# A change to a kernel

A Trainium2 kernel in raw Bass. Each change is traced through the code before it is run; then its result is given, and at the end why.

## The inputs

The reference program's inputs, by name, type and shape:

~~~text
x: float32 [16, 1024, 64]
adj: int32 [1024, 1024]
L0_gnn_W: float32 [64, 64]
L0_gnn_a: float32 [128, 1]
L1_gnn_w0: float32 [1, 1]
L1_gnn_b0: float32 [1]
L1_gnn_wa: float32 [64]
L1_gnn_ba: float32 [64]
L2_gnn_W: float32 [64, 64]
L2_gnn_a: float32 [128, 1]
L3_gnn_Wh: float32 [4, 64, 64]
L3_gnn_bh: float32 [4, 64]
L3_gnn_Wo: float32 [64, 256]
L3_gnn_bo: float32 [64]
L3_gnn_gamma: float32 [64]
L3_gnn_beta: float32 [64]
~~~

## The kernel

This version passes the check below. Parts that the changes do not touch are left out, as marked.

~~~python
from contextlib import ExitStack
import concourse.bass as bass
from concourse import mybir
F32 = mybir.dt.float32
F32R = mybir.dt.float32r
I32 = mybir.dt.int32
ALU = mybir.AluOpType
ACT = mybir.ActivationFunctionType
AX = mybir.AxisListType
BATCH, NODES, DIM = 16, 1024, 64
P = 128
TILES = NODES // P
# ... lines 13 to 18 stand in the diff
COLS = 2
SIDE = P // COLS
SLOPE = 0.2
EPS = 1e-5
INV_SQRT2 = 0.7071067811865476
def wait(engine, semaphore, count):
    if not isinstance(count, int) or count > 0:
        engine.wait_ge(semaphore, count)
def over_nodes(column):
    return column.unsqueeze(2).to_broadcast([P, TILES, DIM])
# ... lines 29 to 32 left out
class Memory:
# ... lines 34 to 37 left out
    def sbuf(self, name, shape, dtype=F32):
        return self.stack.enter_context(self.nc.sbuf_tensor(f"{self.stage}_{name}", shape, dtype))
    def psum(self, name, shape=(P, NODES), dtype=F32):
        return self.stack.enter_context(self.nc.psum_tensor(f"{self.stage}_{name}", list(shape), dtype))
# ... lines 42 to 48 left out
class LayerNorm:
# ... lines 50 to 67 left out
    def mean(self, dve, n):
        dve.wait_ge(self.y_ready, n)
        dve.tensor_reduce(self.sums[:, :], self.y[:, :, :], AX.X, ALU.add).then_inc(self.sums_ready, 1)
        dve.wait_ge(self.sums_ready, n)
        dve.tensor_scalar(self.minus_mean[:, :], self.sums[:, :], -1.0 / DIM, None, ALU.mult)\
           .then_inc(self.mean_ready, 1)
# ... lines 74 to 80 left out
    def variance(self, dve, n):
        dve.wait_ge(self.squares_ready, n)
        dve.tensor_reduce(self.sum_squares[:, :], self.squares[:, :, :], AX.X, ALU.add)\
           .then_inc(self.sum_squares_ready, 1)
        dve.wait_ge(self.sum_squares_ready, n)
        dve.tensor_scalar(self.variances[:, :], self.sum_squares[:, :], 1.0 / DIM, EPS, ALU.mult, ALU.add)\
           .then_inc(self.variance_ready, 1)
# ... lines 88 to 91 left out
class NodeNorm:
    def __init__(self, mem, name, exponent):
# ... lines 94 to 99 left out
        self.variances = mem.sbuf(f"{name}_variances", [P, TILES])
        self.rstd = mem.sbuf(f"{name}_rstd", [P, TILES])
        self.offset = mem.sbuf(f"{name}_offset", [P, TILES])
        self.y_ready = mem.semaphore(f"{name}_y_ready")
        self.sums_ready = mem.semaphore(f"{name}_sums_ready")
        self.mean_ready = mem.semaphore(f"{name}_mean_ready")
        self.sum_squares_ready = mem.semaphore(f"{name}_sum_squares_ready")
# ... lines 107 to 115 stand in the diff
    def sum_up_squares(self, act, n):
        act.wait_ge(self.mean_ready, n)
# ... lines 118 to 120 left out
    def variance(self, dve, n):
        dve.wait_ge(self.sum_squares_ready, TILES * n)
        dve.tensor_scalar(self.variances[:, :], self.sum_squares[:, :], 1.0 / DIM, EPS, ALU.mult, ALU.add)\
           .then_inc(self.variance_ready, 1)
# ... lines 125 to 131 left out
    def write(self, act, n, x, x_written):
        act.wait_ge(self.offset_ready, n)
        for t in range(TILES):
            act.activation(x[:, t, :], self.y[n % 2][:, t, :], ACT.Identity, bias=self.offset[:, t:t + 1],
                           scale=self.rstd[:, t:t + 1]).then_inc(x_written, 1)
def setup(nc, ins, keep):
    with ExitStack() as stack:
        mem = Memory(nc, stack, "setup")
# ... lines 140 to 145 stand in the diff
        consts, masked, turned_full, copied, degree_ready, empty_ready = (
            mem.semaphore(n) for n in ("consts", "masked", "turned_full", "copied", "degree_ready", "empty_ready"))
        adj_v = ins["adj"].rearrange("(t p) j -> p t j", p=P)
        with nc.Block() as block:
# ... lines 150 to 155 left out
            def _(pool):
                pool.memset(keep.ident[:, :], 0.0).then_inc(consts, 1)
                pool.memset(keep.minus_half[:, :], -0.5).then_inc(consts, 1)
# ... lines 159 to 165 stand in the diff
            def _(dve):
# ... lines 167 to 177 stand in the diff
                        pe.wait_ge(copied, i - 1)
                    for j in range(TILES):
                        last = pe.transpose(turned[i % 2][:, j * P:(j + 1) * P], rows[:, i, j * P:(j + 1) * P],
                                            keep.ident[:, :])
# ... lines 182 to 196 left out
def additive_layer(nc, stage, keep, w_in, a_in, x_in=None):
    with ExitStack() as stack:
        mem = Memory(nc, stack, stage)
        sb, sem = mem.sbuf, mem.semaphore
        RING = 4
        PAIRS = TILES // 2
        w = sb("w", [P, DIM])
        w_turned = sb("w_turned", [DIM, 2, DIM])
        a_cols = sb("a_cols", [DIM, 2])
        a_wide = sb("a_wide", [DIM, P + 1])
        w_aug = sb("w_aug", [P, AUG])
        w_wide = sb("w_wide", [P, P])
        x_turned = sb("x_turned", [P, HALF])
        hidden = sb("hidden", [P, TILES, AUG])
        tile_top = sb("tile_top", [P, 1])
# ... lines 212 to 221 stand in the diff
        weights = [sb(f"weights{k}", [P, NODES]) for k in range(RING)]
        recip = sb("recip", [P, TILES])
        mixed = sb("mixed", [P, TILES, DIM])
        negated = sb("negated", [P, TILES, DIM])
        expd = sb("expd", [P, TILES, DIM])
# ... lines 227 to 236 stand in the diff
        x_full, x_ready, tile_top_ready, s1_full, hidden_full, hidden_ready = (
            sem(n) for n in ("x_full", "x_ready", "tile_top_ready", "s1_full", "hidden_full", "hidden_ready"))
        turned_top_full, minus_top_ready, pair_ready, tops_full, top_ready, below_ready, gain_ready, low_ready, above_ready, row_ready = (
            sem(n) for n in ("turned_top_full", "minus_top_ready", "pair_ready", "tops_full", "top_ready",
                             "below_ready", "gain_ready", "low_ready",
                             "above_ready", "row_ready"))
        values_ready, total_full, mean_row_ready = (sem(n) for n in ("values_ready", "total_full", "mean_row_ready"))
        weights_ready, weights_used = sem("weights_ready"), sem("weights_used")
# ... lines 245 to 251 stand in the diff
        def by_tile(psum, a, b):
            return psum[:, :].rearrange("p (t c) -> p t c", c=WIDE)[:, :, a:b]
        with nc.Block() as block:
# ... lines 255 to 263 left out
            def _(pool):
                for s in range(2):
                    pool.memset(values[s][:, :, AUG:WIDE], 0.0).then_inc(empty_tile, 1)
                    pool.memset(mean_row[s][:, :], 0.0).then_inc(empty_tile, 1)
                pool.wait_ge(empty_tile, 4)
                for s in range(2):
                    pool.memset(mean_row[s][0:1, DIM:AUG], 1.0).then_inc(empty_tile, 1)
# ... lines 271 to 279 stand in the diff
                    pool.tensor_tensor(norm.y[(b + 1) % 2][:, :, :], elu[:, :, :], keep.x[:, b, :, :], ALU.add)\
                        .then_inc(norm.y_ready, 1)
                scale_values(0, 0)
                for b in range(BATCH):
                    if b > 1:
                        norm.inverse_deviation(pool, b - 1)
# ... lines 286 to 293 left out
            def _(dve):
                dve.wait_ge(loaded, 64)
                dve.tensor_copy(a_wide[:, 0:1], a_cols[:, 1:2]).then_inc(w_ready, 1)
                dve.tensor_copy(a_wide[:, 1:1 + P], a_cols[:, 0:1].to_broadcast([DIM, P])).then_inc(w_ready, 1)
                dve.wait_ge(w_full, 1)
                for half in range(2):
# ... lines 300 to 328 stand in the diff
                    dve.reciprocal(recip[:, :].unsqueeze(2), by_tile(ps_out, DIM, AUG)).then_inc(recip_ready, 1)
                    dve.wait_ge(recip_ready, b + 1)
                    wait(dve, negated_ready, b)
                    dve.tensor_tensor(mixed[:, :, :], by_tile(ps_out, 0, DIM), over_nodes(recip[:, :]), ALU.mult)\
# ... lines 333 to 337 left out
                def step(b, s):
                    ahead = b + 1 < BATCH
                    weigh(b, s, 0)
# ... lines 341 to 365 stand in the diff
                    step(b, b % 2)
# ... lines 367 to 372 stand in the diff
            def _(act):
                def copy_x(b):
                    act.wait_ge(x_full, b + 1)
                    act.activation(x_turned[:, :], ps_x[:, 0:HALF], ACT.Copy, accum_out=x_sum[b % 2][:, :])\
                       .then_inc(x_ready, 1)
# ... lines 378 to 390 stand in the diff
                    act.wait_ge(hidden_ready, b + 1)
                    act.activation(below[:, :], hidden[:, :, DIM:AUG].rearrange("p t c -> p (t c)"), ACT.Identity,
# ... lines 393 to 406 stand in the diff
                    act.wait_ge(negated_ready, b + 1)
                    wait(act, elu_ready, b)
                    act.activation(expd[:, :, :], negated[:, :, :], ACT.Exp, scale=-1.0).then_inc(expd_ready, 1)
                def step(b, s):
                    ahead = b + 1 < BATCH
                    if ahead:
                        copy_hidden(b + 1)
# ... lines 414 to 425 stand in the diff
                copy_hidden(0)
                copy_mean(0)
                factors(0, 0)
                copy_x(1)
                for b in range(BATCH):
                    step(b, b % 2)
                norm.write(act, BATCH - 1, keep.x[:, BATCH - 2, :, :], x_written)
                exp_of_negative(BATCH - 1)
                norm.sum_up_squares(act, BATCH)
                norm.write(act, BATCH, keep.x[:, BATCH - 1, :, :], x_written)
                act.wait_ge(x_written, TILES * BATCH)
            @block.tensor
            def _(pe):
# ... lines 439 to 445 stand in the diff
                pe.wait_ge(keep.first_x_loaded, 16)
                def turn_x(b):
                    if b == 2:
                        pe.wait_ge(keep.x_loaded, 16)
                    wait(pe, hidden_ready, b)
                    for k in range(PAIRS):
                        last = pe.transpose(ps_x[:, k * P:(k + 1) * P],
# ... lines 453 to 483 stand in the diff
                    for i in range(TILES):
                        for c in range(COLS):
                            at = i * P + c * SIDE
                            pe.matmul(ps_out[c * SIDE:(c + 1) * SIDE, i * WIDE:i * WIDE + AUG],
                                      keep.empty[:, at:at + SIDE].bitcast(F32), mean_row[b % 2][:, :],
# ... lines 489 to 495 stand in the diff
                            part = slice(c * SIDE, (c + 1) * SIDE)
                            last = pe.matmul(ps_out[part, i * WIDE:i * WIDE + AUG],
                                             weights[t % RING][:, i * P + c * SIDE:i * P + (c + 1) * SIDE],
                                             values[s][:, t, 0:AUG], start=False,
                                             stop=(t == TILES - 1),
                                             skip_group_check=True)
                    last.then_inc(weights_used, 1)
                def step(b, s):
# ... lines 504 to 522 stand in the diff
                for b in range(BATCH):
                    step(b, b % 2)
def dot_layer(nc, stage, keep, ins, out):
    with ExitStack() as stack:
        mem = Memory(nc, stack, stage)
        sb, sem = mem.sbuf, mem.semaphore
        RING = 4
        PAIRS = HEADS // 2
# ... lines 531 to 549 left out
        ones = sb("ones", [P, P], F32R)
# ... lines 551 to 568 left out
        weights = [sb(f"weights{k}", [P, NODES]) for k in range(RING)]
# ... lines 570 to 578 left out
        ps_out = mem.psum("ps_out")
# ... lines 580 to 592 left out
        scores_full, exp_ready, weights_ready, weights_used = (
            sem(n) for n in ("scores_full", "exp_ready", "weights_ready", "weights_used"))
# ... lines 595 to 597 left out
        def rows(h):
            return slice(h * DIM, (h + 1) * DIM)
# ... lines 600 to 631 left out
        with nc.Block() as block:
            @block.sync
            def _(sp):
# ... lines 635 to 638 left out
                for k, name in enumerate(("L3_gnn_bo", "L3_gnn_gamma", "L3_gnn_beta")):
                    sp.dma_start(rows_in[:, k, :], ins[name].unsqueeze(0).to_broadcast([P, DIM])).then_inc(loaded, 16)
# ... lines 641 to 665 left out
            def _(pool):
# ... lines 667 to 672 left out
                pool.memset(ones[:, :].bitcast(F32), 1.0).then_inc(set_up, 1)
# ... lines 674 to 676 left out
                for h in range(HALVES):
                    pool.memset(minus_sum[rows(h), h * DIM:h * DIM + 1].bitcast(F32), -1.0).then_inc(set_up, 1)
                    pool.memset(select[h * DIM:h * DIM + 1, h:h + 1], 1.0).then_inc(set_up, 1)
                pool.wait_ge(loaded, 16 * LOADS)
                def stage_x(b, s, used):
                    pool.wait_ge(set_up, SET_UP)
                    wait(pool, weights_used, used)
                    pool.tensor_copy(x_stage[s][:, :, :, 1:DIM], keep.x[:, b, :, 1:DIM].unsqueeze(2)
                                     .to_broadcast([P, TILES, 2, DIM - 1])).then_inc(staged, 1)
# ... lines 686 to 720 left out
                def write_x(n):
# ... lines 722 to 724 left out
                    pool.tensor_tensor(keep.x[:, n - 1, :, :], outer.centred[:, :, :], over_nodes(outer.rstd[:, :]),
                                       ALU.mult).then_inc(x_written, 1)
# ... lines 727 to 1014 left out
            def _(pe):
                pe.wait_ge(twice_ready, 5)
                pe.wait_ge(loaded, 16 * LOADS)
                for h in range(HEADS):
                    part = rows(h % 2)
# ... lines 1020 to 1031 left out
                def turn_x(b, s):
                    pe.wait_ge(staged, b + 1)
                    for t in range(TILES):
                        last = pe.transpose(ps_prep[:, chunk(t)], x_stage[s][:, t, :, :].rearrange("p k c -> p (k c)"),
                                            keep.ident[:, :])
                        if t % PER_BANK == PER_BANK - 1:
                            last.then_inc(x_full, 1)
# ... lines 1039 to 1064 left out
                def make_heads(b, pair):
                    pe.wait_ge(head_recip_ready, PAIRS * b + pair + 1)
# ... lines 1067 to 1085 left out
                def scores_heads(st, after_heads):
                    if st.t == 0:
                        pe.wait_ge(g_low_ready, PAIRS * st.b + st.phase + 1)
# ... lines 1089 to 1126 left out
                def multiply_heads(st):
# ... lines 1128 to 1134 left out
                    for g in range(2):
                        pe.wait_ge(weights_ready, st.item + g + 1)
# ... lines 1137 to 1140 left out
                        last.then_inc(weights_used, 1)
                def multiply_second(q, slot, n, p, wait_out):
# ... lines 1143 to 1145 left out
                    for u in range(2):
                        t = 2 * p + u
                        pe.wait_ge(weights_ready, 2 * q + u + 1)
# ... lines 1149 to 1154 left out
                        last.then_inc(weights_used, 1)
# ... lines 1156 to 1161 left out
                def jobs(st):
                    at, ended, b, s = st.name, st.has_ended, st.b, st.s
                    if at == ("s0" if ended else "s1") and not st.first:
                        pe.wait_ge(g_low_ready, PAIRS * b + 1)
# ... lines 1166 to 1172 left out
                    if at == "s5":
                        pe.wait_ge(g_low_ready, PAIRS * b + 1)
# ... lines 1175 to 1178 left out
                    if at == "r0" and not st.first:
                        pe.wait_ge(g_low_ready, PAIRS * b + 2)
# ... lines 1181 to 1183 left out
                    if at == ("r0" if st.first else "r2") and not st.last:
                        pe.wait_ge(g_low_ready, PAIRS * b + 2)
# ... lines 1186 to 1195 left out
                    if at == ("r5" if st.first else "r4"):
                        if st.first:
                            pe.wait_ge(g_low_ready, PAIRS + 1)
# ... lines 1199 to 1237 left out
def feature_layer(nc, stage, keep, ins):
    with ExitStack() as stack:
        mem = Memory(nc, stack, stage)
        sb, sem = mem.sbuf, mem.semaphore
        BOTH = 2 * DIM
        HALVES = 2
# ... lines 1244 to 1251 left out
        feat = [sb(f"feat{k}", [P, TILES, DIM]) for k in range(2)]
        product = [sb(f"product{k}", [P, TILES, DIM]) for k in range(2)]
        tile_top = sb("tile_top", [P, DIM])
        top = sb("top", [DIM, 1])
        top_biased = sb("top_biased", [DIM, 1])
        top_square = sb("top_square", [DIM, DIM])
# ... lines 1258 to 1264 stand in the diff
        nearly_one = sb("nearly_one", [P, TILES, DIM])
        minus_mixed = sb("minus_mixed", [P, TILES, DIM])
        mixed = sb("mixed", [P, TILES, DIM])
        norm = LayerNorm(mem, "norm", keep.minus_half)
        ps_top = mem.psum("ps_top", (P, HALF))
        ps_wide = mem.psum("ps_wide", (P, HALF))
        ps_total = mem.psum("ps_total", (P, HALF))
        ps_out = [mem.psum(f"ps_out{k}", (P, HALF)) for k in range(HALVES)]
# ... lines 1273 to 1276 left out
        feat_ready, product_ready, tile_top_ready, top_full, top_ready, biased_ready, square_ready, wide_full = (
            sem(n) for n in ("feat_ready", "product_ready", "tile_top_ready", "top_full", "top_ready",
# ... lines 1279 to 1281 left out
        total_full, count_ready, totals_ready, totals_low_ready = (
            sem(n) for n in ("total_full", "count_ready", "totals_ready", "totals_low_ready"))
        out_full, turned_ready, back_full, logs_ready, near_ready, one_ready, minus_ready, mixed_ready, x_written = (
            sem(n) for n in ("out_full", "turned_ready", "back_full", "logs_ready", "near_ready", "one_ready",
# ... lines 1286 to 1288 left out
        def half_nodes(h):
            return slice(h * HALF, (h + 1) * HALF)
# ... lines 1291 to 1297 left out
        def has(b):
            return 0 <= b < BATCH
        with nc.Block() as block:
            @block.sync
            def _(sp):
                sp.dma_start(scalars[:, 0:1], ins["L1_gnn_w0"].to_broadcast([P, 1])).then_inc(loaded, 16)
                sp.dma_start(scalars[:, 1:2], ins["L1_gnn_b0"].unsqueeze(0).to_broadcast([P, 1]))\
                  .then_inc(loaded, 16)
                sp.dma_start(factor_row[:, :], ins["L1_gnn_wa"].unsqueeze(0).to_broadcast([P, DIM]))\
                  .then_inc(loaded, 16)
                sp.dma_start(bias_col[:, :], ins["L1_gnn_ba"].unsqueeze(1)).then_inc(loaded, 16)
# ... lines 1309 to 1318 stand in the diff
                    pool.wait_ge(soft_ready, b + 1)
                    wait(pool, total_full, b - 1)
                    pool.tensor_tensor(feat[s][:, :, :], positive[s][:, :, :], soft[s][:, :, :], ALU.add)\
# ... lines 1322 to 1331 left out
                def residual(b):
                    pool.wait_ge(mixed_ready, HALVES * (b + 1))
                    pool.tensor_tensor(norm.y[:, :, :], mixed[:, :, :], keep.x[:, b, :, :], ALU.add)\
                        .then_inc(norm.y_ready, 1)
                def write_x(b):
                    pool.wait_ge(norm.rstd_ready, b + 1)
                    pool.tensor_tensor(keep.x[:, b, :, :], norm.centred[:, :, :], over_nodes(norm.rstd[:, :]),
                                       ALU.mult).then_inc(x_written, 1)
# ... lines 1340 to 1357 left out
            def _(dve):
                dve.wait_ge(loaded, 64)
                dve.wait_ge(count_ready, 4)
                dve.tensor_scalar(scalars[:, 2:3], scalars[:, 0:1], INV_SQRT2, None, ALU.mult)\
                   .then_inc(scale_ready, 1)
                def find_tile_top(b, s):
                    dve.wait_ge(product_ready, b + 1)
                    dve.tensor_reduce(tile_top[:, :], product[s][:, :, :].rearrange("p t d -> p d t"), AX.X, ALU.max)\
                       .then_inc(tile_top_ready, 1)
                def find_top(b):
                    dve.wait_ge(top_full, b + 1)
                    dve.tensor_reduce(top[:, :], ps_top[0:DIM, 0:P], AX.X, ALU.max).then_inc(top_ready, 1)
                    dve.wait_ge(top_ready, b + 1)
                    wait(dve, square_ready, b)
                    dve.tensor_scalar(top_biased[:, :], top[:, :], bias_col[:, 0:1], bias_col[:, 0:1], ALU.add,
                                      ALU.subtract).then_inc(biased_ready, 1)
                def shift(b, s):
                    dve.wait_ge(wide_full, b + 1)
                    wait(dve, exp_ready, b)
                    dve.tensor_tensor(shifted[:, :, :], product[s][:, :, :], over_tiles(ps_wide[:, 0:DIM]), ALU.subtract)\
                       .then_inc(shifted_ready, 1)
                def split(b, s):
                    dve.wait_ge(exact_ready, b + 1)
                    dve.wait_ge(high_ready, 2 * (b + 1))
                    dve.tensor_tensor(parts[s][:, :, 1, :], exact[:, :, :], parts[s][:, :, 0, :].bitcast(F32),
                                      ALU.subtract).then_inc(rest_ready, 1)
                def divide(b, h):
# ... lines 1385 to 1389 left out
                    dve.scalar_tensor_tensor(out=minus_mixed[:, nodes, :], in0=values_of(h), scalar=-1.0,
                                             in1=near[:, nodes, :], op0=ALU.mult, op1=ALU.mult).then_inc(minus_ready, 1)
                    dve.wait_ge(one_ready, HALVES * b + h + 1)
                    dve.wait_ge(minus_ready, HALVES * b + h + 1)
                    wait(dve, norm.y_ready, b)
                    dve.scalar_tensor_tensor(out=mixed[:, nodes, :], in0=nearly_one[:, nodes, :], scalar=2.0,
                                             in1=minus_mixed[:, nodes, :], op0=ALU.subtract, op1=ALU.mult)\
                       .then_inc(mixed_ready, 1)
# ... lines 1398 to 1415 stand in the diff
                        find_tile_top(b + 2, s)
                    if has(b):
                        divide(b, 0)
                    if has(b - 1):
                        norm.mean(dve, b)
                find_tile_top(0, 0)
# ... lines 1422 to 1428 left out
            def _(act):
                act.preload_act_table_set("natural_log_exp_and_others")
                act.wait_ge(scale_ready, 1)
                act.wait_ge(count_ready, 4)
                def softplus(b, s):
                    act.activation(scaled[:, :, :], keep.x[:, b, :, :], ACT.Abs, bias=scalars[:, 1:2],
                                   scale=scalars[:, 2:3]).then_inc(scaled_ready, 1)
                    act.wait_ge(scaled_ready, b + 1)
                    wait(act, feat_ready, b - 1)
                    act.activation(decayed[:, :, :], scaled[:, :, :], ACT.Exp, scale=-1.0).then_inc(decayed_ready, 1)
                    act.activation(positive[s][:, :, :], keep.x[:, b, :, :], ACT.Relu, bias=scalars[:, 1:2],
                                   scale=scalars[:, 2:3]).then_inc(positive_ready, 1)
                    act.wait_ge(decayed_ready, b + 1)
                    act.activation(soft[s][:, :, :], decayed[:, :, :], ACT.Ln, bias=1.0).then_inc(soft_ready, 1)
                def square_top(b):
                    act.wait_ge(biased_ready, b + 1)
                    wait(act, wide_full, b)
                    act.activation(top_square[:, :], keep.ident[0:DIM, 0:DIM], ACT.Copy, scale=top_biased[:, 0:1])\
                       .then_inc(square_ready, 1)
                def exp(b):
                    act.wait_ge(shifted_ready, b + 1)
                    wait(act, rest_ready, b)
                    act.activation(exact[:, :, DIM:BOTH], shifted[:, :, :], ACT.Exp).then_inc(exp_ready, 1)
                def round_weights(b, s):
                    act.wait_ge(exp_ready, b + 1)
                    wait(act, out_full, HALVES * (b - 1))
                    act.activation(parts[s][:, :, 0, DIM:BOTH], exact[:, :, DIM:BOTH], ACT.Copy).then_inc(high_ready, 1)
                def round_products(b, s):
                    act.wait_ge(exact_ready, b + 1)
                    act.activation(parts[s][:, :, 0, 0:DIM], exact[:, :, 0:DIM], ACT.Copy).then_inc(high_ready, 1)
# ... lines 1459 to 1465 stand in the diff
                    act.activation(turned[:, half_nodes(h)], ps_out[h][:, :], ACT.Copy).then_inc(turned_ready, 1)
                def invert(b, h):
# ... lines 1468 to 1471 left out
                    wait(act, minus_ready, HALVES * (b - 1) + h + 1)
                    act.activation(near[:, nodes, :], logs[:, nodes, :], ACT.Exp, scale=-1.0).then_inc(near_ready, 1)
# ... lines 1474 to 1491 stand in the diff
                        copy_turned(b, 0)
                        invert(b, 0)
                softplus(0, 0)
                square_top(0)
                exp(0)
                round_weights(0, 0)
# ... lines 1498 to 1502 left out
            def _(pe):
                def turn_top(b):
                    pe.wait_ge(tile_top_ready, b + 1)
                    wait(pe, top_ready, b)
                    pe.matmul(ps_top[0:DIM, 0:P], tile_top[:, :], keep.ident[:, :], start=True, stop=True)\
                      .then_inc(top_full, 1)
                def spread_top(b):
                    pe.wait_ge(square_ready, b + 1)
                    wait(pe, shifted_ready, b)
                    pe.matmul(ps_wide[:, 0:DIM], keep.ones[0:DIM, :], top_square[:, :], start=True, stop=True)\
                      .then_inc(wide_full, 1)
                def sum_up(b, s):
# ... lines 1515 to 1521 stand in the diff
                    if h == 0:
                        pe.wait_ge(rest_ready, b + 1)
                    wait(pe, turned_ready, HALVES * (b - 1) + h + 1)
                    for t in range(HALF_TILES):
                        for part in range(2):
                            pe.matmul(ps_out[h][:, :], parts[s][:, t, part, :], keep.mask[:, t, half_nodes(h)],
                                      start=(t == 0 and part == 0), stop=False)
                def multiply_last(b, s, h):
                    for t in range(HALF_TILES, TILES):
                        for part in range(2):
# ... lines 1532 to 1541 stand in the diff
                    for n in range(HALF_TILES):
                        last = pe.transpose(ps_back[h][:, n * P:(n + 1) * P],
# ... lines 1544 to 1560 stand in the diff
                        turn_back(b, 0)
                        multiply_last(b, s, 1)
                turn_top(0)
                spread_top(0)
                sum_up(0, 0)
# ... lines 1566 to 1571 left out
        self.mask = mem.sbuf("mask", [P, TILES, NODES], F32R)
        self.empty = mem.sbuf("empty", [P, NODES], F32R)
        self.ident = mem.sbuf("ident", [P, P])
        self.ones = mem.sbuf("ones", [P, P])
# ... lines 1576 to 1578 left out
        keep = Keep(Memory(nc, stack, "keep"))
# ... lines 1580 to 1600 left out
~~~

## The check

Each version is built for the chip and then run in the instruction-level simulator with its race detector on. The run must end, and the outputs must be finite and agree with the reference within bounds. A version can fail by a data race, a semaphore race, a deadlock, NaN or inf, wrong values, a read of memory that it has not written, or a refusal by the build. The simulator fills memory that was never written with NaN and refuses most reads of bytes that still belong to an earlier tile.

## Change 1, to the kernel above

~~~diff
--- before.py
+++ after.py
@@ -13,6 +13,7 @@
 HALF = 512
 HALVES = NODES // HALF
 PER_BANK = TILES // HALVES
+LOW = 32
 HEADS = 4
 AUG = DIM + 1
 WIDE = 128
@@ -107,9 +108,10 @@
         self.variance_ready = mem.semaphore(f"{name}_variance_ready")
         self.rstd_ready = mem.semaphore(f"{name}_rstd_ready")
         self.offset_ready = mem.semaphore(f"{name}_offset_ready")
-    def mean(self, dve, n):
+    def add_up(self, dve, n):
         dve.wait_ge(self.y_ready, n)
         dve.tensor_reduce(self.sums[:, :], self.y[n % 2][:, :, :], AX.X, ALU.add).then_inc(self.sums_ready, 1)
+    def mean(self, dve, n):
         dve.wait_ge(self.sums_ready, n)
         dve.tensor_scalar(self.minus_mean[:, :], self.sums[:, :], -1.0 / DIM, None, ALU.mult)\
            .then_inc(self.mean_ready, 1)
@@ -140,6 +142,7 @@
         adj = mem.sbuf("adj", [P, TILES, NODES], I32)
         rows = mem.sbuf("rows", [P, TILES, NODES])
         ones = mem.sbuf("ones", [P, P], F32R)
+        row_used = mem.sbuf("row_used", [P, 1])
         degree = mem.psum("degree")
         turned = [mem.psum(f"turned{k}") for k in range(2)]
         loaded = [mem.semaphore(f"loaded{t}") for t in range(TILES)]
@@ -159,7 +162,11 @@
                 pool.memset(ones[:, :].bitcast(F32), 1.0).then_inc(consts, 1)
                 pool.memset(keep.ones[:, :], 1.0).then_inc(consts, 1)
                 pool.memset(keep.x[:, BATCH, :, :], 0.0).then_inc(consts, 1)
-                pool.wait_ge(consts, 5)
+                pool.memset(row_used[:, :], 0.0).then_inc(consts, 1)
+                pool.wait_ge(consts, 6)
+                for row in (0, LOW):
+                    pool.memset(row_used[row:row + 1, :], 1.0).then_inc(consts, 1)
+                pool.wait_ge(consts, 8)
                 pool.affine_select(out=keep.ident[:, :], in_=keep.ident[:, :], compare_op=ALU.not_equal, fill=1.0,
                                    base=0, pattern=[[-1, P]], channel_multiplier=1).then_inc(consts, 1)
             @block.vector
@@ -167,11 +174,13 @@
                 for t in range(TILES):
                     dve.wait_ge(loaded[t], 16)
                     dve.tensor_scalar(rows[:, t, :], adj[:, t, :], 0.0, None, ALU.is_gt).then_inc(masked, 1)
+                dve.wait_ge(consts, 9)
                 dve.wait_ge(degree_ready, 1)
-                dve.tensor_scalar(keep.empty[:, :], degree[:, :], 0.0, None, ALU.is_equal).then_inc(empty_ready, 1)
+                dve.tensor_scalar(keep.empty[:, :], degree[:, :], 0.0, row_used[:, 0:1], ALU.is_equal, ALU.mult)\
+                   .then_inc(empty_ready, 1)
             @block.tensor
             def _(pe):
-                pe.wait_ge(consts, 6)
+                pe.wait_ge(consts, 9)
                 for i in range(TILES):
                     pe.wait_ge(masked, i + 1)
                     if i >= 2:
@@ -212,10 +221,8 @@
         top_pair = sb("top_pair", [1, 2])
         tops = sb("tops", [P, 2])
         below = sb("below", [P, TILES])
-        low = sb("low", [P, TILES])
         gain = [sb(f"gain{k}", [P, TILES]) for k in range(2)]
         above = sb("above", [P, NODES])
-        row = [sb(f"row{k}", [P, NODES]) for k in range(2)]
         values = [sb(f"values{k}", [P, TILES, WIDE]) for k in range(2)]
         x_sum = [sb(f"x_sum{k}", [P, 1]) for k in range(2)]
         mean_row = [sb(f"mean_row{k}", [P, AUG]) for k in range(2)]
@@ -227,10 +234,12 @@
         elu = sb("elu", [P, TILES, DIM])
         norm = NodeNorm(mem, "norm", keep.minus_half)
         ps_x = mem.psum("ps_x")
-        ps_s1 = mem.psum("ps_s1")
-        ps_small = mem.psum("ps_small", (P, HALF))
-        ps_total = mem.psum("ps_total", (P, HALF))
+        ps_row = [mem.psum(f"ps_row{k}") for k in range(2)]
         ps_out = mem.psum("ps_out")
+        free = HALF + PAIRS * AUG
+        turned_cols = slice(free, free + P)
+        tops_cols = slice(free + P, free + P + 2)
+        total_cols = slice(free + P + 2, free + P + 2 + DIM)
         empty_tile = sem("empty_tile")
         loaded, w_full, w_ready, prod_full, prod_ready = (
             sem(n) for n in ("loaded", "w_full", "w_ready", "prod_full", "prod_ready"))
@@ -245,7 +254,7 @@
         recip_ready, mixed_ready, negated_ready, expd_ready, elu_ready, x_written = (
             sem(n) for n in ("recip_ready", "mixed_ready", "negated_ready", "expd_ready", "elu_ready", "x_written"))
         def slot_cols(k, h):
-            at = (h * PAIRS + k) * WIDE
+            at = h * HALF + k * AUG
             return slice(at, at + AUG)
         def rows(h):
             return slice(h * DIM, (h + 1) * DIM)
@@ -271,9 +280,9 @@
                 def scale_values(b, s):
                     pool.wait_ge(low_ready, b + 1)
                     wait(pool, weights_used, TILES * (b - 1))
-                    pool.tensor_tensor(values[s][:, :, 0:DIM], hidden[:, :, 0:DIM], over_nodes(low[:, :]),
-                                       ALU.mult).then_inc(values_ready, 1)
-                    pool.tensor_copy(values[s][:, :, DIM:AUG], low[:, :].unsqueeze(2)).then_inc(values_ready, 1)
+                    pool.tensor_tensor(values[s][:, :, 0:DIM], hidden[:, :, 0:DIM],
+                                       values[s][:, :, DIM:AUG].to_broadcast([P, TILES, DIM]), ALU.mult)\
+                        .then_inc(values_ready, 1)
                 def residual(b):
                     wait(pool, x_written, TILES * (b - 1))
                     pool.wait_ge(elu_ready, b + 1)
@@ -300,29 +309,31 @@
                     dve.tensor_copy(w_turned[:, half, :], ps_x[0:DIM, 0:DIM]).then_inc(w_ready, 1)
                 dve.tensor_copy(w_aug[:, 0:DIM], w[:, :]).then_inc(w_ready, 1)
                 dve.wait_ge(prod_full, 1)
-                dve.tensor_copy(w_aug[:, DIM:AUG], ps_s1[:, 0:1]).then_inc(prod_ready, 1)
-                dve.tensor_copy(w_wide[:, :], ps_s1[:, 1:1 + P]).then_inc(prod_ready, 1)
+                dve.tensor_copy(w_aug[:, DIM:AUG], ps_row[0][:, 0:1]).then_inc(prod_ready, 1)
+                dve.tensor_copy(w_wide[:, :], ps_row[0][:, 1:1 + P]).then_inc(prod_ready, 1)
                 def find_tile_top(b):
                     dve.wait_ge(hidden_ready, b + 1)
                     dve.tensor_reduce(tile_top[:, :], hidden[:, :, DIM:AUG].rearrange("p t c -> p (t c)"), AX.X,
                                       ALU.max).then_inc(tile_top_ready, 1)
+                def find_minus_top(b):
+                    dve.wait_ge(turned_top_full, b + 1)
+                    dve.tensor_reduce(top_pair[:, 0:1], ps_x[0:1, turned_cols], AX.X, ALU.max, negate=True)\
+                       .then_inc(minus_top_ready, 1)
                 def find_top(b):
-                    dve.wait_ge(turned_top_full, b + 1)
-                    dve.tensor_reduce(top_pair[:, 0:1], ps_small[0:1, 0:P], AX.X, ALU.max, negate=True)\
-                       .then_inc(minus_top_ready, 1)
                     dve.wait_ge(minus_top_ready, b + 1)
                     dve.tensor_scalar(top_pair[:, 1:2], top_pair[:, 0:1], -1.0, None, ALU.mult)\
                        .then_inc(pair_ready, 1)
                 def copy_tops(b):
                     dve.wait_ge(tops_full, b + 1)
-                    dve.tensor_copy(tops[:, :], ps_small[:, P:P + 2]).then_inc(top_ready, 1)
+                    dve.tensor_copy(tops[:, :], ps_x[:, tops_cols]).then_inc(top_ready, 1)
                 def weigh(b, s, t):
                     if t == 0:
                         dve.wait_ge(row_ready, b + 1)
                         dve.wait_ge(gain_ready, b + 1)
                     wait(dve, weights_used, TILES * b + t - RING + 1)
-                    dve.scalar_tensor_tensor(out=weights[t % RING][:, :], in0=row[s][:, :],
-                                             scalar=gain[s][:, t:t + 1], in1=keep.mask[:, t, :].bitcast(F32),
+                    dve.scalar_tensor_tensor(out=weights[t % RING][:, :],
+                                             in0=ps_row[s][:, :], scalar=gain[s][:, t:t + 1],
+                                             in1=keep.mask[:, t, :].bitcast(F32),
                                              op0=ALU.max, op1=ALU.mult).then_inc(weights_ready, 1)
                 def divide(b):
                     dve.wait_ge(weights_used, TILES * (b + 1))
@@ -341,25 +352,30 @@
                     if b:
                         divide(b - 1)
                     weigh(b, s, 1)
+                    if ahead:
+                        find_tile_top(b + 1)
+                    weigh(b, s, 2)
                     if b > 1:
                         norm.variance(dve, b - 1)
                     if ahead:
-                        find_tile_top(b + 1)
+                        find_minus_top(b + 1)
                     if b:
                         apply_elu(b - 1)
-                    weigh(b, s, 2)
                     if ahead:
                         find_top(b + 1)
                     weigh(b, s, 3)
                     weigh(b, s, 4)
                     if ahead:
                         copy_tops(b + 1)
+                    weigh(b, s, 5)
+                    if b:
+                        norm.add_up(dve, b)
+                    weigh(b, s, 6)
                     if b:
                         norm.mean(dve, b)
-                    weigh(b, s, 5)
-                    weigh(b, s, 6)
                     weigh(b, s, 7)
                 find_tile_top(0)
+                find_minus_top(0)
                 find_top(0)
                 copy_tops(0)
                 for b in range(BATCH):
@@ -367,6 +383,7 @@
                 norm.variance(dve, BATCH - 1)
                 divide(BATCH - 1)
                 apply_elu(BATCH - 1)
+                norm.add_up(dve, BATCH)
                 norm.mean(dve, BATCH)
                 norm.variance(dve, BATCH)
             @block.scalar
@@ -378,13 +395,14 @@
                 def copy_mean(b):
                     act.wait_ge(total_full, b + 1)
                     wait(act, weights_used, TILES * (b - 1))
-                    act.activation(mean_row[b % 2][0:1, 0:DIM], ps_total[0:1, 0:DIM], ACT.Copy, scale=1.0 / NODES)\
+                    act.activation(mean_row[b % 2][0:1, 0:DIM], ps_x[0:1, total_cols], ACT.Copy, scale=1.0 / NODES)\
                        .then_inc(mean_row_ready, 1)
                 def copy_hidden(b):
                     act.wait_ge(hidden_full, b + 1)
-                    wait(act, values_ready, 2 * b)
+                    wait(act, values_ready, b)
                     act.activation(hidden[:, :, :].rearrange("p (k h) c -> p k h c", h=HALVES),
-                                   ps_x[:, :].rearrange("p (h k c) -> p k h c", h=HALVES, c=WIDE)[:, :, :, 0:AUG],
+                                   ps_x[:, :].rearrange("p (h r) -> p h r", h=HALVES)[:, :, 0:PAIRS * AUG]
+                                   .rearrange("p h (k c) -> p k h c", c=AUG),
                                    ACT.Copy).then_inc(hidden_ready, 1)
                 def factors(b, s):
                     act.wait_ge(top_ready, b + 1)
@@ -393,14 +411,16 @@
                                    bias=tops[:, 0:1]).then_inc(below_ready, 1)
                     act.wait_ge(s1_full, b + 1)
                     act.activation(above[:, :].rearrange("p (k h q) -> p h k q", h=HALVES, q=P),
-                                   ps_s1[:, :].rearrange("p (h k q) -> p h k q", h=HALVES, q=P), ACT.Relu,
+                                   ps_row[s][:, :].rearrange("p (h k q) -> p h k q", h=HALVES, q=P), ACT.Relu,
                                    bias=tops[:, 1:2]).then_inc(above_ready, 1)
                     act.wait_ge(below_ready, b + 1)
                     wait(act, weights_ready, TILES * (b - 1))
                     act.activation(gain[s][:, :], below[:, :], ACT.Exp, scale=1.0 - SLOPE).then_inc(gain_ready, 1)
-                    act.activation(low[:, :], below[:, :], ACT.Exp, scale=SLOPE).then_inc(low_ready, 1)
+                    wait(act, weights_used, TILES * (b - 1))
+                    act.activation(values[s][:, :, DIM:AUG], below[:, :].unsqueeze(2), ACT.Exp, scale=SLOPE)\
+                       .then_inc(low_ready, 1)
                     act.wait_ge(above_ready, b + 1)
-                    act.activation(row[s][:, :], above[:, :], ACT.Exp, scale=SLOPE - 1.0).then_inc(row_ready, 1)
+                    act.activation(ps_row[s][:, :], above[:, :], ACT.Exp, scale=SLOPE - 1.0).then_inc(row_ready, 1)
                 def exp_of_negative(b):
                     act.wait_ge(mixed_ready, b + 1)
                     act.activation(negated[:, :, :], mixed[:, :, :], ACT.Relu, scale=-1.0).then_inc(negated_ready, 1)
@@ -414,12 +434,12 @@
                         copy_mean(b + 1)
                     if b:
                         exp_of_negative(b - 1)
+                    if b + 2 < BATCH:
+                        copy_x(b + 2)
                     if b > 1:
                         norm.write(act, b - 1, keep.x[:, b - 2, :, :], x_written)
                     if ahead:
                         factors(b + 1, 1 - s)
-                    if b + 2 < BATCH:
-                        copy_x(b + 2)
                     if b:
                         norm.sum_up_squares(act, b)
                 copy_x(0)
@@ -439,7 +459,7 @@
                 pe.wait_ge(loaded, 64)
                 pe.transpose(ps_x[0:DIM, 0:DIM], w[0:DIM, :], keep.ident[0:DIM, 0:DIM]).then_inc(w_full, 1)
                 pe.wait_ge(w_ready, 5)
-                pe.matmul(ps_s1[:, 0:P + 1], w_turned[:, :, :].rearrange("c k d -> c (k d)"), a_wide[:, :], start=True, stop=True)\
+                pe.matmul(ps_row[0][:, 0:P + 1], w_turned[:, :, :].rearrange("c k d -> c (k d)"), a_wide[:, :], start=True, stop=True)\
                   .then_inc(prod_full, 1)
                 pe.wait_ge(prod_ready, 2)
                 pe.wait_ge(empty_tile, 6)
@@ -453,31 +473,33 @@
                                             keep.x[:, b, 2 * k:2 * k + 2, :].rearrange("p t c -> p (t c)"),
                                             keep.ident[:, :])
                     last.then_inc(x_full, 1)
+                def sum_up(b):
+                    wait(pe, mean_row_ready, b)
+                    pe.matmul(ps_x[0:1, total_cols], x_sum[b % 2][:, :], w_aug[:, 0:DIM], start=True, stop=True)\
+                      .then_inc(total_full, 1)
                 def project(b):
                     pe.wait_ge(x_ready, b + 1)
+                    wait(pe, top_ready, b)
+                    sum_up(b)
                     for k in range(PAIRS):
                         for h in range(HALVES):
                             last = pe.matmul(ps_x[:, slot_cols(k, h)], x_turned[rows(h), k * P:(k + 1) * P],
                                              w_aug[rows(h), :], start=True, stop=True)
                     last.then_inc(hidden_full, 1)
-                    wait(pe, above_ready, b)
+                    wait(pe, weights_ready, TILES * (b - 1))
                     for h in range(HALVES):
-                        last = pe.matmul(ps_s1[:, h * HALF:(h + 1) * HALF], w_wide[rows(h), 0:P],
+                        last = pe.matmul(ps_row[b % 2][:, h * HALF:(h + 1) * HALF], w_wide[rows(h), 0:P],
                                          x_turned[rows(h), :], start=True, stop=True)
                     last.then_inc(s1_full, 1)
                 def turn_top(b):
                     pe.wait_ge(tile_top_ready, b + 1)
-                    wait(pe, top_ready, b)
-                    pe.matmul(ps_small[0:1, 0:P], tile_top[:, :], keep.ident[:, :], start=True, stop=True)\
+                    pe.wait_ge(mean_row_ready, b + 1)
+                    pe.matmul(ps_x[0:1, turned_cols], tile_top[:, :], keep.ident[:, :], start=True, stop=True)\
                       .then_inc(turned_top_full, 1)
                 def spread_tops(b):
                     pe.wait_ge(pair_ready, b + 1)
-                    pe.matmul(ps_small[:, P:P + 2], keep.ones[0:1, :], top_pair[:, :], start=True, stop=True)\
+                    pe.matmul(ps_x[:, tops_cols], keep.ones[0:1, :], top_pair[:, :], start=True, stop=True)\
                       .then_inc(tops_full, 1)
-                def sum_up(b):
-                    wait(pe, mean_row_ready, b)
-                    pe.matmul(ps_total[0:1, 0:DIM], x_sum[b % 2][:, :], w_aug[:, 0:DIM], start=True, stop=True)\
-                      .then_inc(total_full, 1)
                 def multiply_empty(b):
                     pe.wait_ge(mean_row_ready, b + 1)
                     wait(pe, mixed_ready, b)
@@ -489,7 +511,8 @@
                                       start=(i % PER_BANK == 0), stop=False, skip_group_check=True)
                 def multiply(b, s, t):
                     if t == 0:
-                        pe.wait_ge(values_ready, 2 * (b + 1))
+                        pe.wait_ge(low_ready, b + 1)
+                        pe.wait_ge(values_ready, b + 1)
                     pe.wait_ge(weights_ready, TILES * b + t + 1)
                     for i in range(TILES):
                         for c in range(COLS):
@@ -504,19 +527,17 @@
                     ahead = b + 1 < BATCH
                     if ahead:
                         project(b + 1)
-                        sum_up(b + 1)
                     multiply_empty(b)
                     for t in range(TILES):
                         multiply(b, s, t)
                         if t == 0 and ahead:
                             turn_top(b + 1)
+                        if t == 1 and b + 2 < BATCH:
+                            turn_x(b + 2)
                         if t == 2 and ahead:
                             spread_tops(b + 1)
-                        if t == 4 and b + 2 < BATCH:
-                            turn_x(b + 2)
                 turn_x(0)
                 project(0)
-                sum_up(0)
                 turn_top(0)
                 spread_tops(0)
                 turn_x(1)
@@ -1258,7 +1279,7 @@
         shifted = sb("shifted", [P, TILES, DIM])
         exact = sb("exact", [P, TILES, BOTH])
         parts = [sb(f"parts{k}", [P, TILES, 2, BOTH], F32R) for k in range(2)]
-        totals = [sb(f"totals{k}", [P, 2, BOTH], F32R) for k in range(2)]
+        totals = [sb(f"totals{k}", [P, BOTH], F32R) for k in range(2)]
         turned = sb("turned", [P, NODES])
         logs = sb("logs", [P, TILES, DIM])
         near = sb("near", [P, TILES, DIM])
@@ -1309,10 +1330,10 @@
             @block.gpsimd
             def _(pool):
                 for k in range(2):
-                    pool.memset(totals[k][:, :, :].bitcast(F32), 0.0).then_inc(count_ready, 1)
+                    pool.memset(totals[k][:, :].bitcast(F32), 0.0).then_inc(count_ready, 1)
                 pool.wait_ge(count_ready, 2)
                 for k in range(2):
-                    pool.memset(totals[k][0:1, 0, DIM:BOTH].bitcast(F32), float(NODES)).then_inc(count_ready, 1)
+                    pool.memset(totals[k][0:1, DIM:BOTH].bitcast(F32), float(NODES)).then_inc(count_ready, 1)
                 pool.wait_ge(loaded, 64)
                 pool.wait_ge(count_ready, 4)
                 def score_nodes(b, s):
@@ -1398,18 +1419,18 @@
                 def lower_totals(b, s):
                     dve.wait_ge(totals_ready, b + 1)
                     wait(dve, out_full, HALVES * (b - 1))
-                    dve.tensor_tensor(totals[s][0:1, 1, 0:DIM], ps_total[0:1, 0:DIM],
-                                      totals[s][0:1, 0, 0:DIM].bitcast(F32), ALU.subtract)\
+                    dve.tensor_tensor(totals[s][LOW:LOW + 1, 0:DIM], ps_total[LOW:LOW + 1, 0:DIM],
+                                      totals[s][LOW:LOW + 1, 0:DIM].bitcast(F32), ALU.subtract)\
                        .then_inc(totals_low_ready, 1)
                 def step(b, s):
+                    if has(b - 2):
+                        norm.variance(dve, b - 1)
                     if has(b + 1):
                         find_top(b + 1)
-                        shift(b + 1, 1 - s)
-                    if has(b - 2):
-                        norm.variance(dve, b - 1)
                     if has(b - 1):
                         divide(b - 1, 1)
                     if has(b + 1):
+                        shift(b + 1, 1 - s)
                         lower_totals(b + 1, 1 - s)
                         split(b + 1, 1 - s)
                     if has(b + 2):
@@ -1459,7 +1480,7 @@
                 def copy_totals(b, s):
                     act.wait_ge(total_full, b + 1)
                     wait(act, out_full, HALVES * (b - 1))
-                    act.activation(totals[s][0:1, 0, 0:DIM], ps_total[0:1, 0:DIM], ACT.Copy).then_inc(totals_ready, 1)
+                    act.activation(totals[s][0:LOW + 1, 0:DIM], ps_total[0:LOW + 1, 0:DIM], ACT.Copy).then_inc(totals_ready, 1)
                 def copy_turned(b, h):
                     act.wait_ge(out_full, HALVES * b + h + 1)
                     wait(act, back_full, HALVES * (b - 1) + h + 1)
@@ -1474,18 +1495,17 @@
                 def step(b, s):
                     if has(b - 1):
                         copy_turned(b - 1, 1)
-                    if has(b + 1):
-                        square_top(b + 1)
                     if has(b - 2):
                         norm.square(act, b - 1)
                     if has(b + 2):
                         softplus(b + 2, s)
                     if has(b + 1):
-                        exp(b + 1)
-                        round_weights(b + 1, 1 - s)
+                        square_top(b + 1)
                     if has(b - 1):
                         invert(b - 1, 1)
                     if has(b + 1):
+                        exp(b + 1)
+                        round_weights(b + 1, 1 - s)
                         copy_totals(b + 1, 1 - s)
                         round_products(b + 1, 1 - s)
                     if has(b):
@@ -1515,7 +1535,7 @@
                     pe.wait_ge(feat_ready, b + 1)
                     wait(pe, totals_low_ready, b)
                     for t in range(TILES):
-                        last = pe.matmul(ps_total[0:1, 0:DIM], keep.ones[:, 0:1], feat[s][:, t, :],
+                        last = pe.matmul(ps_total[0:LOW + 1, 0:DIM], keep.ones[:, 0:LOW + 1], feat[s][:, t, :],
                                          start=(t == 0), stop=(t == TILES - 1))
                     last.then_inc(total_full, 1)
                 def multiply_first(b, s, h):
@@ -1532,10 +1552,8 @@
                             pe.matmul(ps_out[h][:, :], parts[s][:, t, part, :], keep.mask[:, t, half_nodes(h)],
                                       start=False, stop=False)
                     pe.wait_ge(totals_low_ready, b + 1)
-                    for part in range(2):
-                        last = pe.matmul(ps_out[h][:, :], totals[s][:, part, :], keep.empty[:, half_nodes(h)],
-                                         start=False, stop=(part == 1))
-                    last.then_inc(out_full, 1)
+                    pe.matmul(ps_out[h][:, :], totals[s][:, :], keep.empty[:, half_nodes(h)], start=False, stop=True)\
+                      .then_inc(out_full, 1)
                 def turn_back(b, h):
                     pe.wait_ge(turned_ready, HALVES * b + h + 1)
                     wait(pe, mixed_ready, HALVES * (b - 1) + h + 1)
@@ -1544,17 +1562,16 @@
                                             turned[:, h * HALF + n * P:h * HALF + (n + 1) * P], keep.ident[:, :])
                     last.then_inc(back_full, 1)
                 def step(b, s):
+                    if has(b):
+                        multiply_first(b, s, 0)
                     if has(b + 1):
                         turn_top(b + 1)
-                    if has(b):
-                        multiply_first(b, s, 0)
                     if has(b - 1):
                         turn_back(b - 1, 1)
-                    if has(b + 1):
-                        spread_top(b + 1)
                     if has(b):
                         multiply_last(b, s, 0)
                     if has(b + 1):
+                        spread_top(b + 1)
                         sum_up(b + 1, 1 - s)
                     if has(b):
                         multiply_first(b, s, 1)
~~~

### Trace

1. Hunks in order.
 - Constant `LOW = 32`.
 - NodeNorm: `mean` split into `add_up` and `mean`.
 - Setup: `row_used`, `consts` now 6, 8, 9; `keep.empty` multiplied by `row_used`.
 - Additive layer: `low`, `row`, `ps_s1`, `ps_small`, `ps_total` go; `ps_row[2]` comes; top, tops and total columns move into `ps_x`; `slot_cols` packed by AUG; the low factor goes into `values[s][:, :, DIM:AUG]` from ScalarE; `values_ready` once per batch; DVE, ACT and PE steps reordered.
 - Feature layer: `totals` is `[P, BOTH]`, low part in row 32; one final matmul; all three steps reordered.

2. Setup counts. Memsets of ident, minus_half, ones, keep.ones and keep.x make 5, and row_used 6. `wait_ge(consts, 6)` orders the zero fill before the two row memsets, which reach 8; the affine_select makes 9. DVE and PE both wait for 9, so `row_used` is complete before `keep.empty` reads it. The rows start at partitions 0 and 32.

3. Meaning of `keep.empty`. Rows 0 and 32 hold the flag and all others 0. `multiply_empty` contracts it with `mean_row`, memset to 0 with row 0 filled only (`mean_row[s][0:1, DIM:AUG]`, and copy_mean's `[0:1, 0:DIM]`). Row 32 of mean_row is 0, so the result is unchanged. Uses in dot_layer, if any, are among the left-out lines.

4. PSUM space and columns. `ps_x` 2 banks, `ps_row` 4, `ps_out` 2: 8 banks. In `ps_x`, slots are 0..259 and 512..771. `free` = 512 + 260 = 772; turned 772..899, tops 900..901, total 902..965, below 1024. No matmul crosses column 512. copy_hidden's view takes 260 of each 512 and splits by 65, matching `h * HALF + k * AUG`.

5. Can bank 1 of `ps_x` be touched by two engines? Take PE step b. `project(b+1)` waits `top_ready` b+1, so DVE has finished copy_tops(b); `sum_up(b+1)` waits `mean_row_ready` b+1, so ACT has read total b. copy_hidden(b+1) waits `hidden_full`, and copy_mean(b+1) follows on ACT. PE's next bank 1 write, turn_top(b+1), waits `tile_top_ready` b+2 (which follows `hidden_ready` b+2) and `mean_row_ready` b+2: both ACT reads are over. DVE reads after `turned_top_full`; spread_tops waits `pair_ready`, after that read. Each handover has a wait.

6. Bank 0: turn_x(b+2), now after t=1, waits `hidden_ready` b+2, while DVE may read turned columns in bank 1, another bank. copy_x waits `x_full`, and project waits `x_ready`. `x_turned` is overwritten by copy_x(b+2) only after x_full b+3, posted by a transpose after project(b+1)'s matmuls; the Trainium skill's TensorE page states that MATMULs complete in program order.

7. Does a later `start=True` in bank 1 spoil total or hidden columns still to be read? The PSUM page says first_mm clears bits and not data, and each of these is a single start/stop matmul, so the values stay.

8. `ps_row` reuse. project(b) waits `weights_ready` 8(b-1), exactly the eight weigh reads of batch b-2 on the same slot. For b=0 the DVE copies from `ps_row[0]` are closed by `prod_ready` 2; for b=1 slot 1 is fresh; for b=15 the count is 112, the end of batch 13. ACT's relu reads after `s1_full`, its exp overwrites after `above_ready`, and DVE waits `row_ready`. weigh takes one PSUM tensor input, in0; gain and mask are in SBUF. ACT writes fp32, legal in PSUM.

9. `values[s]` column 64. ACT waits `weights_used` 8(b-1): multiplies of b-2 finished, and those had waited `values_ready`, so Pool's read is finished too. Pool waits `low_ready` b+1; PE waits both `low_ready` and `values_ready` b+1. copy_hidden(b) waits `values_ready` b, one increment per batch, so Pool has read hidden b-1. DVE's read of hidden precedes low_ready through the tops chain. The old `low` buffer needs no remaining wait.

10. Cycle in the additive step? PE multiply 0, then turn_top needs find_tile_top(b+1), after weigh 1, which needs copy_hidden from this step's project. Multiply 1, then turn_x. Multiply 2, then spread_tops needs find_top, before weigh 3: it needs variance(b-1), whose squares came in ACT step b-1, and apply_elu(b-1), fed by exp_of_negative early in ACT step b. ACT's early copy_x(b+2) needs only turn_x after multiply 1. write(b-1) needs variance, already issued. factors needs copy_tops, after weigh 4, whose slot needs weights_used 8b+1. add_up(b) needs y_ready b from residual(b-1); its Pool step is partly left out, but either place around scale_values(b+1) is fed, since copy_tops precedes add_up. sum_up_squares needs mean after weigh 6, slot count 8b+3, met after spread_tops. It advances.

11. Norm split. `mean` waits `sums_ready` n from add_up n, with only weigh 6 between. The tail calls both in order. `minus_mean` is overwritten no earlier than before.

12. Feature totals. `ps_total[0:33]` holds the same sum in each row. copy_totals rounds into rows 0..32; after `totals_ready` DVE replaces row 32 by sum minus rounded value, all operands starting at partition 32, one PSUM input. Rows 1..31 are non-zero but meet zero rows of `empty`; rows 33..127 are memset. Column DIM:BOTH is 1024 in row 0 and 0 in row 32, so the count enters once. Reuse waits `out_full` 2(b-1), batch b-2's two halves; ps_total waits `totals_low_ready` b, after both readers.

13. Cycle in the feature step? PE multiply_first(b,0) uses results of step b-1, then turn_top feeds find_top, which feeds square_top, then spread_top, then shift. turn_back(b-1,1) needs copy_turned(b-1,1), first on ACT, and lets invert and divide(b-1,1) run, both placed before exp and shift. multiply_last(b,0) needs lower_totals(b) of the previous step. variance(b-1), first on DVE, needs square(b-1), second on ACT. Could Pool hold square back? Square preceded softplus and exp on ACT in the old order too, so it could not depend on them; find_top and shift feed no printed Pool wait.

14. Feature hazards after the reorder: shift waits exp_ready and wide_full, spread_top waits shifted_ready, exp waits rest_ready; these travel with their functions. `tile_top` is rewritten after find_top(b+1) saw `top_full`.

15. Weighing: no fault is found. The riskiest access is the shared bank 1 of `ps_x`, closed by `pe.wait_ge(mean_row_ready, b + 1)` in turn_top and `wait(pe, top_ready, b)` in project. Residual doubt is dot_layer's unseen use of `keep.empty`. The forecast is a pass.

Verdict before the run: it passes the check (chance of passing: 83 in 100).

### Result

The version passed the check. It also gave the right result on a Trainium2 chip.

## Why change 1 passed

A near version failed with a data race:

~~~text
RaceCondition: Serialization hazard (Pool instruction with Q7 core 0 writing SBUF partitions 32-47 then Pool instruction with Q7 core 2 writing SBUF partitions 32-47): the earlier instruction is Pool instruction #12 and engine Pool is only synchronized with Pool instructions through #10 when the current instruction issues; two Q7 cores both reading, or both writing, the same 16 SBUF partitions at the same time can corrupt data and hang the Pool engine (seen on trn2 hardware). Make the Pool engine wait for the earlier instruction's completion before it issues the current one.
Earlier instruction:
[cut]
~~~

From that version to this one:

~~~diff
--- before.py
+++ after.py
@@ -167,4 +167,5 @@
                 for row in (0, LOW):
                     pool.memset(row_used[row:row + 1, :], 1.0).then_inc(consts, 1)
+                pool.wait_ge(consts, 8)
                 pool.affine_select(out=keep.ident[:, :], in_=keep.ident[:, :], compare_op=ALU.not_equal, fill=1.0,
                                    base=0, pattern=[[-1, P]], channel_multiplier=1).then_inc(consts, 1)
~~~

The easiest place to break is the Pool chain in setup. `pool.memset(row_used[row:row + 1, :], 1.0)` with `row` 32 starts at partition 32. Pool cores are counted from the operand's start partition, so core 0 does that write. `pool.affine_select(out=keep.ident[:, :], ...)` starts at partition 0, so core 2 serves partitions 32-47.

The two write different tensors, so no data dependency links them. The message's rule is about partitions: two Q7 cores must not both write the same 16 at once. The Trainium skill's GPSIMD page adds that consecutive Pool instructions are no barrier between cores.

`pool.wait_ge(consts, 8)` keeps it right: six full memsets plus two row memsets make 8, so both row writes have completed before `affine_select` issues. The near version lacks only that line. Its message has core 0, then core 2, writing partitions 32-47, with instruction #12 not synchronized. Their text is cut, but the printed lines leave one pair: only the row-32 memset puts core 0 on partitions 32-47, and `affine_select` is the next Pool compute instruction after it. `pool.wait_ge(consts, 6)` likewise separates the full `row_used` fill, where core 2 writes row 32, from the row memset.

The changed version ran correctly on the chip; no chip run of the near version is shown.

The trace in hindsight. The forecast was right. Step 2 counted 6, 8 and 9 correctly, but treated the first wait as data ordering and never asked what the wait for 8 separates. The cores' partition overlap is absent, and step 15 names bank 1 of `ps_x` as the riskiest access instead.

Step 10 is false in "slot count 8b+3, met after spread_tops": weigh 6 waits 8b + 6 - 4 + 1 = 8b+3, which `multiply(b, s, 2)` reaches, and PE has `spread_tops` only after it. Its no-cycle conclusion survives.

Steps 10 and 13 rested partly on left-out Pool lines, and steps 3 and 15 left dot_layer's use of `keep.empty` open. The pass settles those doubts for this run.

To carry over. When a change adds a Pool compute instruction starting at a partition other than 0, work out which Q7 core serves each 16 partitions and check for a completion wait before a neighbouring Pool instruction that writes those partitions from another core, even in a different tensor.
